# A change to a kernel

A Trainium2 kernel in raw Bass. Each change is traced through the code before it is run; then its result is given, and at the end why.

## The kernel

This version passes the check below.

~~~python
from contextlib import ExitStack
import concourse.bass as bass
from concourse import mybir
P = 128
F32 = mybir.dt.float32
F32R = mybir.dt.float32r
I32 = mybir.dt.int32
U32 = mybir.dt.uint32
ALU = mybir.AluOpType
ACT = mybir.ActivationFunctionType
SELECTED = 9
QUAD = 32
NJ = P // QUAD
PAIR = 2
GROUP = 4
EARLY = 2
PARTS = 3
DMA = 16
TURNED_BY = [1, 2, 3, 3, 4, 5, 6, 7, 8]
LAYER1_AFTER = {1: 0, 2: 1, 3: 2, 4: 3}
LAYER2_AFTER = {6: 0, 7: 1}
def feature_order(sizes):
    least = min(sizes)
    chosen = [t for t, v in enumerate(sizes) if v == least][:SELECTED]
    return [t for t in range(len(sizes)) if t not in chosen], chosen
def pair_order(F):
    blocks, pairs = [], []
    for k in range(1, (F + 1) // 2 + 1):
        f0 = F // 2 if k == (F + 1) // 2 else 0
        blocks.append(((F + 1) * f0 + k, F - 1 - f0))
        for f in range(f0, F - 1):
            a, b = divmod((F + 1) * f + k, F)
            pairs.append((min(a, b), max(a, b)))
    assert F % 2 == 1 and len(set(pairs)) == len(pairs) == F * (F - 1) // 2
    return blocks, pairs
def build_dlrm(nc, dense, ids_rows, ids_cols, gathered_tables, selected_tables, w1, b1, w2, b2, w3, out):
    B, D = dense.shape
    NG, NS = len(gathered_tables), len(selected_tables)
    R = 1 + NG
    F = R + NS
    N1, N2 = w1.shape[1], w2.shape[1]
    C1, C2 = N1 // P, N2 // P
    NPAIR = F * (F - 1) // 2
    COLS = PAIR * P
    TURNS = B // COLS
    QT = QUAD * PAIR
    HALF = QUAD // 2
    GROUPS = -(-R // GROUP)
    V = selected_tables[0].shape[0]
    VC = -(-V // P)
    VP = V // VC
    VH = VC // 2
    ZC = -(-NPAIR // P)
    ZP = NPAIR // ZC
    U = C1 + C2 + 1
    assert len(TURNED_BY) == NS and TURNED_BY[-1] < PAIR * GROUPS
    assert D == P and B == TURNS * COLS and V == VC * VP and VC == 2 * VH and 2 * NS % PARTS == 0 and NPAIR == ZC * ZP
    blocks, _ = pair_order(F)
    runs, at = [], 0
    for e0, n in blocks:
        while n:
            m = min(n, ZP - at % ZP)
            runs.append((e0, m, at // ZP, at % ZP))
            e0, n, at = e0 + m * (F + 1), n - m, at + m
    with ExitStack() as ctx:
        def sb(name, shape, dt=F32):
            return ctx.enter_context(nc.sbuf_tensor(name, shape, dt))
        def ps(name, shape):
            return ctx.enter_context(nc.psum_tensor(name, shape, F32))
        def sem(name):
            return ctx.enter_context(nc.semaphore(name))
        idx = sb("idx", [P, PAIR, NG], U32)
        rows_sb = sb("rows_sb", [P, PAIR, R, D])
        ids_sb = sb("ids_sb", [VP, NS, COLS], I32)
        row_ids = sb("row_ids", [VP, VC], I32)
        row_ids_f = sb("row_ids_f", [VP, VC])
        stage = sb("stage", [P, 2, VC * D])
        tab_hi = sb("tab_hi", [VP, NS, VC * D], F32R)
        tab_lo = sb("tab_lo", [VP, NS, VC * D], F32R)
        onehot = sb("onehot", [VP, PARTS, VH, COLS], F32R)
        xt = sb("xt", [P, PAIR, P, F])
        gram_sb = sb("gram_sb", [P, F, QT])
        z_sb = sb("z_sb", [ZP, ZC, COLS])
        z_hi = sb("z_hi", [ZP, ZC, COLS], F32R)
        z_lo = sb("z_lo", [ZP, ZC, COLS], F32R)
        x_sb = sb("x_sb", [P, COLS])
        x_hi = sb("x_hi", [P, COLS], F32R)
        x_lo = sb("x_lo", [P, COLS], F32R)
        w1z_hi = sb("w1z_hi", [ZP, ZC, C1, P], F32R)
        w1z_lo = sb("w1z_lo", [ZP, ZC, C1, P], F32R)
        w1x_hi = sb("w1x_hi", [P, C1, P], F32R)
        w1x_lo = sb("w1x_lo", [P, C1, P], F32R)
        w2_hi = sb("w2_hi", [P, C1, C2, P], F32R)
        w2_lo = sb("w2_lo", [P, C1, C2, P], F32R)
        w3_sb = sb("w3_sb", [P, C2])
        b1_sb = sb("b1_sb", [P, C1])
        b2_sb = sb("b2_sb", [P, C2])
        h1 = sb("h1", [P, 2, COLS])
        h1_hi = sb("h1_hi", [P, C1, COLS], F32R)
        h1_lo = sb("h1_lo", [P, C1, COLS], F32R)
        h2 = sb("h2", [P, C2, COLS])
        y_sb = sb("y_sb", [1, COLS])
        ones = sb("ones", [P, P])
        ident = sb("ident", [P, P])
        turn_ps = ps("turn_ps", [P, 2, 512])
        select_ps = ps("select_ps", [P, 2, 512])
        gram_ps = ps("gram_ps", [P, 2, 512])
        mlp_ps = ps("mlp_ps", [P, 2, 512])
        small_in = sem("small_in")
        stage_in = [sem("stage_in0"), sem("stage_in1")]
        hi_ready = sem("hi_ready")
        lo_ready = sem("lo_ready")
        w1s_ready = sem("w1s_ready")
        ones_ready = sem("ones_ready")
        ident_ready = sem("ident_ready")
        row_ids_ready = sem("row_ids_ready")
        row_ids_f_ready = sem("row_ids_f_ready")
        gram_cleared = sem("gram_cleared")
        idx_in = [sem(f"idx_in{a}") for a in range(PAIR)]
        dense_in = [sem(f"dense_in{a}") for a in range(PAIR)]
        ids_in = [sem("ids_in_early"), sem("ids_in_late")]
        gathered = [[sem(f"gathered{a}_{g}") for g in range(GROUPS)] for a in range(PAIR)]
        onehot_ready = sem("onehot_ready")
        onehot_used = sem("onehot_used")
        selected_copied = sem("selected_copied")
        turned = sem("turned")
        turned_copied = sem("turned_copied")
        gram_ready = sem("gram_ready")
        gram_copied = sem("gram_copied")
        z_out = sem("z_out")
        z_in = sem("z_in")
        z_split = sem("z_split")
        x_copied = sem("x_copied")
        x_split = sem("x_split")
        mlp_ready = sem("mlp_ready")
        mlp_copied = sem("mlp_copied")
        h1_hi_ready = sem("h1_hi_ready")
        h1_lo_ready = sem("h1_lo_ready")
        y_out = sem("y_out")
        z_dram = nc.dram_tensor("z_dram", (F * F, NJ, QT), F32, kind="Internal").ap()
        out_v = out.rearrange("(i a j q) o -> i j a (q o)", a=PAIR, j=NJ, q=QUAD)
        ids_v = ids_cols.rearrange("n (i b) -> i n b", b=COLS)
        xt_dense = xt[:, :, :, 0:1].rearrange("d a (j q) f -> d j a (q f)", j=NJ)
        def by_unit(ap, c):
            return ap.rearrange("d (p c) -> d c p", c=c)
        staged = [(selected_tables[k].rearrange("(p c) d -> p (c d)", c=VC), VP, VC * D,
                   tab_hi[:, k, :], tab_lo[:, k, :], None) for k in range(NS)]
        staged += [(w1[D + c * ZP:D + (c + 1) * ZP, :], ZP, N1, w1z_hi[:, c, :, :], w1z_lo[:, c, :, :], C1)
                   for c in range(ZC)]
        staged += [(w2[:, :].rearrange("(p c) n -> p (c n)", c=C1), P, C1 * N2, w2_hi, w2_lo, C2)]
        def staged_view(k):
            _, n, cols, _, _, units = staged[k]
            v = stage[0:n, k % 2, 0:cols]
            if k < NS:
                return v
            if k < NS + ZC:
                return v.rearrange("d (p c) -> d c p", c=units)
            return v.rearrange("d (k p c) -> d k c p", k=C1, c=units)
        NST = len(staged)
        w1s = stage[:, NST % 2, 0:N1]
        block = ctx.enter_context(nc.Block())
        @block.sync
        def _(sp):
            def load_rows(i, a, first):
                if not first:
                    sp.wait_ge(turned, (i - 1) * (PAIR * GROUPS) + GROUPS * (a + 1))
                    sp.nop(nofuse=True)
                sp.dma_start(idx[:, a, :], ids_rows[bass.ds(i * COLS + a * P, P), :].bitcast(U32)
                             ).then_inc(idx_in[a], DMA)
                sp.dma_start(rows_sb[:, a, 0, :], dense[bass.ds(i * COLS + a * P, P), :]).then_inc(dense_in[a], DMA)
            def load_ids(i, late, first):
                k0, k1 = (EARLY, NS) if late else (0, EARLY)
                if not first:
                    sp.wait_ge(onehot_ready, (i - 1) * (2 * NS) + 2 * k1)
                    sp.nop(nofuse=True)
                sp.dma_start(ids_sb[:, k0:k1, :], ids_v[bass.ds(i, 1), k0:k1, :].to_broadcast([VP, k1 - k0, COLS])
                             ).then_inc(ids_in[late], DMA)
            def move_z(i, first):
                sp.wait_ge(gram_copied, (i + 1) * (2 * PAIR))
                sp.nop(nofuse=True)
                if not first:
                    sp.wait_ge(z_in, i * (DMA * len(runs)))
                    sp.nop(nofuse=True)
                for j in range(NJ):
                    sp.dma_start(z_dram[:, j, :].rearrange("(f g) q -> f g q", g=F),
                                 gram_sb[j * QUAD:j * QUAD + F, :, :]).then_inc(z_out, DMA)
                sp.wait_ge(z_out, (i + 1) * (DMA * NJ))
                sp.nop(nofuse=True)
                if not first:
                    sp.wait_ge(z_split, i * 2)
                    sp.nop(nofuse=True)
                for e0, n, c, p0 in runs:
                    sp.dma_start(z_sb[p0:p0 + n, c, :],
                                 z_dram[e0:e0 + (n - 1) * (F + 1) + 1:F + 1, :, :].rearrange("e j q -> e (j q)")
                                 ).then_inc(z_in, DMA)
            def store_y(i):
                sp.wait_ge(mlp_copied, (i + 1) * U)
                sp.nop(nofuse=True)
                sp.dma_start(out_v[bass.ds(i, 1)], y_sb[0:1, :].rearrange("o (j a q) -> o j a q", j=NJ, a=PAIR)
                             ).then_inc(y_out, DMA)
            def load_staged(k):
                if k >= 2:
                    sp.wait_ge(lo_ready, k - 1)
                src, n, cols = staged[k][:3]
                sp.dma_start(stage[0:n, k % 2, 0:cols], src).then_inc(stage_in[k % 2], DMA)
            def ahead(i):
                load_ids(i, 0, False)
                load_rows(i, 0, False)
                load_ids(i, 1, False)
                load_rows(i, 1, False)
            load_rows(0, 0, True)
            load_staged(0)
            load_ids(0, 0, True)
            load_staged(1)
            load_ids(0, 1, True)
            load_rows(0, 1, True)
            for k in range(2, NS + 2):
                load_staged(k)
            sp.dma_start(w3_sb[:, :], w3.rearrange("(p c) o -> p (c o)", c=C2)).then_inc(small_in, DMA)
            sp.dma_start(b1_sb[:, :], b1.rearrange("(p c) -> p c", c=C1)).then_inc(small_in, DMA)
            sp.dma_start(b2_sb[:, :], b2.rearrange("(p c) -> p c", c=C2)).then_inc(small_in, DMA)
            ahead(1)
            for k in range(NS + 2, NST):
                load_staged(k)
            sp.wait_ge(lo_ready, NST - 1)
            for h, r0 in enumerate((0, D + NPAIR)):
                sp.dma_start(stage[:, NST % 2, h * N1:(h + 1) * N1], w1[r0:r0 + D, :]).then_inc(stage_in[NST % 2], DMA)
            move_z(0, True)
            ahead(2)
            move_z(1, False)
            with sp.Fori(2, TURNS - 1) as i:
                ahead(i + 1)
                store_y(i - 2)
                move_z(i, False)
            store_y(TURNS - 3)
            move_z(TURNS - 1, False)
            store_y(TURNS - 2)
            store_y(TURNS - 1)
            sp.wait_ge(y_out, TURNS * DMA)
        @block.gpsimd
        def _(gp):
            def gather(i, a, first):
                gp.wait_ge(idx_in[a], (i + 1) * DMA)
                for g in range(GROUPS):
                    if not first:
                        gp.wait_ge(turned, (i - 1) * (PAIR * GROUPS) + a * GROUPS + g + 1)
                        gp.nop(nofuse=True)
                    for f in range(max(g * GROUP, 1), min((g + 1) * GROUP, R)):
                        gp.indirect_dma_start(
                            out=rows_sb[:, a, f, :], out_offset=None, in_=gathered_tables[f - 1],
                            in_offset=bass.IndirectOffsetOnAxis(ap=idx[:, a, f - 1:f], axis=0)
                        ).then_inc(gathered[a][g], DMA)
            gp.iota(row_ids[:, :], pattern=[[1, VC]], base=0, channel_multiplier=VC).then_inc(row_ids_ready, 1)
            gp.memset(ones[:, :], 1.0).then_inc(ones_ready, 1)
            gp.wait_ge(ones_ready, 1)
            gp.affine_select(ident[:, :], ones[:, :], pattern=[[-1, P]], compare_op=ALU.is_equal, fill=0.0,
                             base=0, channel_multiplier=1).then_inc(ident_ready, 1)
            for a in range(PAIR):
                gather(0, a, True)
            with gp.Fori(1, TURNS) as i:
                for a in range(PAIR):
                    gather(i, a, False)
        @block.scalar
        def _(act):
            def copy_selected(i, k):
                act.wait_ge(onehot_used, i * (2 * NS) + 2 * k + 2)
                act.copy(xt[:, :, :, R + k:R + k + 1].rearrange("d a p f -> d a (p f)"),
                         select_ps[:, k % 2, 0:COLS].rearrange("d (a p) -> d a p", a=PAIR)
                         ).then_inc(selected_copied, 1)
            def copy_turned(i, t, first):
                a, g = t // GROUPS, t % GROUPS
                if t == 0 and not first:
                    act.wait_ge(x_copied, i)
                n = min(GROUP, R - g * GROUP)
                act.wait_ge(turned, i * (PAIR * GROUPS) + t + 1)
                act.copy(xt[:, a, :, g * GROUP:g * GROUP + n].rearrange("d p f -> d f p"),
                         turn_ps[:, t % 2, 0:n * P].rearrange("d (f p) -> d f p", p=P)).then_inc(turned_copied, 1)
            def layer1(i, u, first):
                act.wait_ge(mlp_ready, i * U + u + 1)
                if not (first and u < 2):
                    act.wait_ge(h1_lo_ready, i * C1 + u - 1)
                act.activation(h1[:, u % 2, :], mlp_ps[:, u % 2, 0:COLS], ACT.Relu, bias=b1_sb[:, u:u + 1]
                               ).then_inc(mlp_copied, 1)
                act.wait_ge(mlp_copied, i * U + u + 1)
                act.copy(h1_hi[:, u, :], h1[:, u % 2, :]).then_inc(h1_hi_ready, 1)
            def layer2(i, c):
                act.wait_ge(mlp_ready, i * U + C1 + c + 1)
                act.activation(h2[:, c, :], mlp_ps[:, (C1 + c) % 2, 0:COLS], ACT.Relu, bias=b2_sb[:, c:c + 1]
                               ).then_inc(mlp_copied, 1)
            def result(i, first):
                act.wait_ge(mlp_ready, (i + 1) * U)
                if not first:
                    act.wait_ge(y_out, i * DMA)
                act.copy(y_sb[0:1, :], mlp_ps[0:1, (U - 1) % 2, 0:COLS]).then_inc(mlp_copied, 1)
            def pair(i, first, mlp, first_mlp):
                done = 0
                for k in range(NS):
                    if first:
                        split_hi(k + 1)
                    copy_selected(i, k)
                    for t in range(done, TURNED_BY[k]):
                        copy_turned(i, t, first)
                    done = TURNED_BY[k]
                    if mlp and k in LAYER1_AFTER:
                        layer1(i - 2, LAYER1_AFTER[k], first_mlp)
                    if mlp and k in LAYER2_AFTER:
                        layer2(i - 2, LAYER2_AFTER[k])
                for t in range(done, PAIR * GROUPS - 1):
                    copy_turned(i, t, first)
                if mlp:
                    result(i - 2, first_mlp)
                copy_turned(i, PAIR * GROUPS - 1, first)
            def mlp(i):
                for u in range(C1):
                    layer1(i, u, False)
                for c in range(C2):
                    layer2(i, c)
                result(i, False)
            def split_hi(k):
                act.wait_ge(stage_in[k % 2], (k // 2 + 1) * DMA)
                act.copy(staged[k][3][:], staged_view(k)).then_inc(hi_ready, 1)
            split_hi(0)
            pair(0, True, False, False)
            for k in range(NS + 1, NST):
                split_hi(k)
            act.wait_ge(w1s_ready, 1)
            act.copy(w1x_hi[:, :, :], by_unit(w1s, C1)).then_inc(hi_ready, 1)
            act.wait_ge(small_in, 3 * DMA)
            pair(1, False, False, False)
            pair(2, False, True, True)
            with act.Fori(3, TURNS) as i:
                pair(i, False, True, False)
            mlp(TURNS - 2)
            mlp(TURNS - 1)
        @block.vector
        def _(dve):
            def split_lo(k):
                dve.wait_ge(hi_ready, k + 1)
                dve.tensor_tensor(staged[k][4][:], staged_view(k), staged[k][3][:].bitcast(F32), ALU.subtract
                                  ).then_inc(lo_ready, 1)
            def make_onehot(i, n, first):
                k, h = n // 2, n % 2
                if h == 0 and k in (0, EARLY):
                    dve.wait_ge(ids_in[k // EARLY], (i + 1) * DMA)
                if not (first and n < PARTS):
                    dve.wait_ge(onehot_used, i * (2 * NS) + n + 1 - PARTS)
                for c in range(VH):
                    ins = dve.tensor_scalar(onehot[:, n % PARTS, c, :], ids_sb[:, k, :],
                                            row_ids_f[:, h * VH + c:h * VH + c + 1], None, ALU.is_equal)
                ins.then_inc(onehot_ready, 1)
            def copy_grams(i, a, first):
                if a == 0 and not first:
                    dve.wait_ge(z_out, i * (DMA * NJ))
                for b in range(2):
                    dve.wait_ge(gram_ready, i * (2 * PAIR) + 2 * a + b + 1)
                    q0 = a * QUAD + b * HALF
                    dve.tensor_copy(gram_sb[:, :, q0:q0 + HALF],
                                    gram_ps[:, b, 0:HALF * F].rearrange("p (q g) -> p g q", g=F)
                                    ).then_inc(gram_copied, 1)
            def copy_x(i, first):
                dve.wait_ge(turned_copied, (i + 1) * (PAIR * GROUPS))
                if not first:
                    dve.wait_ge(x_split, i * 2)
                dve.tensor_copy(x_sb[:, :].rearrange("d (j a q) -> d j a q", j=NJ, a=PAIR), xt_dense
                                ).then_inc(x_copied, 1)
            def split(i, first):
                dve.wait_ge(z_in, (i + 1) * (DMA * len(runs)))
                dve.wait_ge(x_copied, i + 1)
                if not first:
                    dve.wait_ge(mlp_ready, (i - 1) * U + C1)
                dve.tensor_copy(z_hi[:, :, :], z_sb[:, :, :]).then_inc(z_split, 1)
                dve.tensor_copy(x_hi[:, :], x_sb[:, :]).then_inc(x_split, 1)
                dve.wait_ge(z_split, 2 * i + 1)
                dve.tensor_tensor(z_lo[:, :, :], z_sb[:, :, :], z_hi[:, :, :].bitcast(F32), ALU.subtract
                                  ).then_inc(z_split, 1)
                dve.wait_ge(x_split, 2 * i + 1)
                dve.tensor_tensor(x_lo[:, :], x_sb[:, :], x_hi[:, :].bitcast(F32), ALU.subtract
                                  ).then_inc(x_split, 1)
            def split_h1(i, u):
                dve.wait_ge(h1_hi_ready, i * C1 + u + 1)
                dve.tensor_tensor(h1_lo[:, u, :], h1[:, u % 2, :], h1_hi[:, u, :].bitcast(F32), ALU.subtract
                                  ).then_inc(h1_lo_ready, 1)
            def pair(i, first, last):
                for n in range(PARTS, 2 * NS):
                    make_onehot(i, n, False)
                    if n % 2 and n // 2 - 1 in LAYER1_AFTER and not first:
                        split_h1(i - 2, LAYER1_AFTER[n // 2 - 1])
                split(i - 1, first)
                if not last:
                    for n in range(PARTS):
                        make_onehot(i + 1, n, False)
                copy_grams(i, 0, False)
                copy_grams(i, 1, False)
                copy_x(i, False)
            for b in range(2):
                dve.memset(gram_ps[:, b, 0:HALF * F], 0.0).then_inc(gram_cleared, 1)
            dve.wait_ge(row_ids_ready, 1)
            dve.tensor_copy(row_ids_f[:, :], row_ids[:, :]).then_inc(row_ids_f_ready, 1)
            dve.wait_ge(row_ids_f_ready, 1)
            for k in range(NS):
                split_lo(k)
                for h in range(2):
                    make_onehot(0, 2 * k + h, True)
            for n in range(PARTS):
                make_onehot(1, n, False)
            copy_grams(0, 0, True)
            for k in range(NS, NS + 1):
                split_lo(k)
            copy_grams(0, 1, True)
            for k in range(NS + 1, NST):
                split_lo(k)
            dve.wait_ge(stage_in[NST % 2], (NST // 2 + 2) * DMA)
            dve.tensor_tensor(w1s, w1s, stage[:, NST % 2, N1:2 * N1], ALU.add
                              ).then_inc(w1s_ready, 1)
            dve.wait_ge(hi_ready, NST + 1)
            dve.tensor_tensor(w1x_lo[:, :, :], by_unit(w1s, C1), w1x_hi[:, :, :].bitcast(F32), ALU.subtract
                              ).then_inc(lo_ready, 1)
            copy_x(0, True)
            pair(1, True, False)
            with dve.Fori(2, TURNS - 1) as i:
                pair(i, False, False)
            pair(TURNS - 1, False, True)
            for u in range(C1):
                split_h1(TURNS - 2, u)
            split(TURNS - 1, False)
            for u in range(C1):
                split_h1(TURNS - 1, u)
        @block.tensor
        def _(pe):
            def select(i, k, first):
                if first:
                    pe.wait_ge(lo_ready, k + 1)
                if not (first and k < 2):
                    pe.wait_ge(selected_copied, i * NS + max(k - 1, 0))
                for h in range(2):
                    n = 2 * k + h
                    pe.wait_ge(onehot_ready, i * (2 * NS) + n + 1)
                    for c in range(VH):
                        for tab in (tab_hi, tab_lo):
                            c0 = (h * VH + c) * D
                            mm = pe.matmul(select_ps[:, k % 2, 0:COLS], tab[:, k, c0:c0 + D],
                                           onehot[:, n % PARTS, c, :],
                                           start=(c0 == 0 and tab is tab_hi),
                                           stop=(c0 == (VC - 1) * D and tab is tab_lo))
                    mm.then_inc(onehot_used, 1)
            def turn(i, t, first):
                a, g = t // GROUPS, t % GROUPS
                if g == 0:
                    pe.wait_ge(dense_in[a], (i + 1) * DMA)
                n = min(GROUP, R - g * GROUP)
                pe.wait_ge(gathered[a][g], (i + 1) * (DMA * (n - 1 if g == 0 else n)))
                if not (first and t < 2):
                    pe.wait_ge(turned_copied, i * (PAIR * GROUPS) + t - 1)
                for m in range(n):
                    mm = pe.transpose(turn_ps[:, t % 2, m * P:(m + 1) * P],
                                      rows_sb[:, a, g * GROUP + m, :], ident[:, :])
                mm.then_inc(turned, 1)
            def grams(i, a, first):
                pe.wait_ge(turned_copied, i * (PAIR * GROUPS) + (a + 1) * GROUPS)
                pe.wait_ge(selected_copied, (i + 1) * NS)
                for b in range(2):
                    if not (first and a == 0):
                        pe.wait_ge(gram_copied, i * (2 * PAIR) + 2 * a + b - 1)
                    for q in range(HALF):
                        for j in range(NJ):
                            p = j * QUAD + b * HALF + q
                            mm = pe.matmul(gram_ps[j * QUAD:j * QUAD + F, b, q * F:(q + 1) * F],
                                           xt[:, a, p, :], xt[:, a, p, :], start=True, stop=True,
                                           tile_position=(0, j * QUAD))
                    mm.then_inc(gram_ready, 1)
            def layer1(i, u, first):
                if u == 0:
                    pe.wait_ge(z_split, (i + 1) * 2)
                    pe.wait_ge(x_split, (i + 1) * 2)
                if not (first and u < 2):
                    pe.wait_ge(mlp_copied, i * U + max(u - 1, 0))
                o = mlp_ps[:, u % 2, 0:COLS]
                for c in range(ZC):
                    for n, (w, z) in enumerate(((w1z_hi, z_hi), (w1z_hi, z_lo), (w1z_lo, z_hi))):
                        pe.matmul(o, w[:, c, u, :], z[:, c, :], start=(c == 0 and n == 0), stop=False)
                for n, (w, x) in enumerate(((w1x_hi, x_hi), (w1x_hi, x_lo), (w1x_lo, x_hi))):
                    mm = pe.matmul(o, w[:, u, :], x[:, :], start=False, stop=(n == 2))
                mm.then_inc(mlp_ready, 1)
            def layer2(i, m):
                if m == 0:
                    pe.wait_ge(h1_lo_ready, (i + 1) * C1)
                u = C1 + m
                pe.wait_ge(mlp_copied, i * U + u - 1)
                for c in range(C1):
                    for n, (w, h) in enumerate(((w2_hi, h1_hi), (w2_hi, h1_lo), (w2_lo, h1_hi))):
                        mm = pe.matmul(mlp_ps[:, u % 2, 0:COLS], w[:, c, m, :], h[:, c, :],
                                       start=(c == 0 and n == 0), stop=(c == C1 - 1 and n == 2))
                mm.then_inc(mlp_ready, 1)
            def result(i):
                pe.wait_ge(mlp_copied, i * U + U - 1)
                for c in range(C2):
                    mm = pe.matmul(mlp_ps[0:1, (U - 1) % 2, 0:COLS], w3_sb[:, c:c + 1], h2[:, c, :],
                                   start=(c == 0), stop=(c == C2 - 1))
                mm.then_inc(mlp_ready, 1)
            def pair(i, first, mlp, first_mlp):
                done = 0
                for k in range(NS):
                    select(i, k, first)
                    for t in range(done, TURNED_BY[k]):
                        turn(i, t, first)
                    done = TURNED_BY[k]
                    if mlp and k in LAYER1_AFTER:
                        layer1(i - 2, LAYER1_AFTER[k], first_mlp)
                    if mlp and k in LAYER2_AFTER:
                        layer2(i - 2, LAYER2_AFTER[k])
                grams(i, 0, first)
                for t in range(done, PAIR * GROUPS - 1):
                    turn(i, t, first)
                if mlp:
                    result(i - 2)
                turn(i, PAIR * GROUPS - 1, first)
                grams(i, 1, first)
            def mlp(i):
                for u in range(C1):
                    layer1(i, u, False)
                for m in range(C2):
                    layer2(i, m)
                result(i)
            pe.wait_ge(ident_ready, 1)
            pe.wait_ge(gram_cleared, 2)
            pair(0, True, False, False)
            pair(1, False, False, False)
            pe.wait_ge(lo_ready, NST + 1)
            pe.wait_ge(small_in, 3 * DMA)
            pair(2, False, True, True)
            with pe.Fori(3, TURNS) as i:
                pair(i, False, True, False)
            mlp(TURNS - 2)
            mlp(TURNS - 1)
def kernel(**inputs):
    import numpy as np
    import concourse.bacc as bacc
    from concourse.bass_utils import run_bass_kernel_spmd as run
    B, NT = inputs["ids"].shape
    D = inputs["r_dense_features"].shape[1]
    rows, chosen = feature_order([inputs[f"tbl_{t}"].shape[0] for t in range(NT)])
    feature = [0] + [t + 1 for t in rows + chosen]
    F = NT + 1
    where = {}
    for a in range(F):
        for b in range(a + 1, F):
            where[a, b] = D + len(where)
    _, pairs = pair_order(F)
    order = [where[min(feature[a], feature[b]), max(feature[a], feature[b])] for a, b in pairs]
    w1 = inputs["W_top1"]
    order = list(range(D)) + order + list(range(D + len(order), w1.shape[0]))
    ids = np.asarray(inputs["ids"])
    given = {"dense": inputs["r_dense_features"], "ids_rows": ids[:, rows], "ids_cols": ids[:, chosen].T,
             "w1": np.asarray(w1)[order], "b1": inputs["b_top1"], "w2": inputs["W_top2"],
             "b2": inputs["b_top2"], "w3": inputs["W_top3"]}
    given.update({f"tbl_{t}": inputs[f"tbl_{t}"] for t in range(NT)})
    nc = bacc.Bacc("TRN2", target_bir_lowering=False, num_devices=1)
    arrays, aps = {}, {}
    for name, a in given.items():
        a = np.ascontiguousarray(a)
        arrays["in_" + name] = a
        aps[name] = nc.dram_tensor("in_" + name, a.shape, mybir.dt.from_np(a.dtype), kind="ExternalInput").ap()
    out = nc.dram_tensor("out", (B, 1), F32, kind="ExternalOutput").ap()
    build_dlrm(nc, aps["dense"], aps["ids_rows"], aps["ids_cols"], [aps[f"tbl_{t}"] for t in rows],
               [aps[f"tbl_{t}"] for t in chosen], aps["w1"], aps["b1"], aps["w2"], aps["b2"], aps["w3"], out)
    r = run(nc, [arrays], core_ids=[0])
    return r.results[0]["out"]
~~~

## The check

Each version is built for the chip and then run in the instruction-level simulator with its race detector on. The run must end, and the outputs must be finite and agree with the reference within bounds. A version can fail by a data race, a semaphore race, a deadlock, NaN or inf, wrong values, a read of memory that it has not written, or a refusal by the build. The simulator fills memory that was never written with NaN and refuses most reads of bytes that still belong to an earlier tile.

## Change 1, to the kernel above

~~~diff
--- before.py
+++ after.py
@@ -13,8 +13,8 @@
 NJ = P // QUAD
 PAIR = 2
 GROUP = 4
-EARLY = 2
-PARTS = 3
+EARLY = 3
+PARTS = 6
 DMA = 16
 TURNED_BY = [1, 2, 3, 3, 4, 5, 6, 7, 8]
 LAYER1_AFTER = {1: 0, 2: 1, 3: 2, 4: 3}
@@ -75,15 +75,18 @@
         row_ids = sb("row_ids", [VP, VC], I32)
         row_ids_f = sb("row_ids_f", [VP, VC])
         stage = sb("stage", [P, 2, VC * D])
+        late = sb("late", [P, ZC + 1 + 2 + C2, COLS])
+        z_sb = late[0:ZP, 0:ZC, :]
+        x_sb = late[:, ZC, :]
+        h1 = late[:, ZC + 1:ZC + 3, :]
+        h2 = late[:, ZC + 3:ZC + 3 + C2, :]
         tab_hi = sb("tab_hi", [VP, NS, VC * D], F32R)
         tab_lo = sb("tab_lo", [VP, NS, VC * D], F32R)
         onehot = sb("onehot", [VP, PARTS, VH, COLS], F32R)
         xt = sb("xt", [P, PAIR, P, F])
         gram_sb = sb("gram_sb", [P, F, QT])
-        z_sb = sb("z_sb", [ZP, ZC, COLS])
         z_hi = sb("z_hi", [ZP, ZC, COLS], F32R)
         z_lo = sb("z_lo", [ZP, ZC, COLS], F32R)
-        x_sb = sb("x_sb", [P, COLS])
         x_hi = sb("x_hi", [P, COLS], F32R)
         x_lo = sb("x_lo", [P, COLS], F32R)
         w1z_hi = sb("w1z_hi", [ZP, ZC, C1, P], F32R)
@@ -95,10 +98,8 @@
         w3_sb = sb("w3_sb", [P, C2])
         b1_sb = sb("b1_sb", [P, C1])
         b2_sb = sb("b2_sb", [P, C2])
-        h1 = sb("h1", [P, 2, COLS])
         h1_hi = sb("h1_hi", [P, C1, COLS], F32R)
         h1_lo = sb("h1_lo", [P, C1, COLS], F32R)
-        h2 = sb("h2", [P, C2, COLS])
         y_sb = sb("y_sb", [1, COLS])
         ones = sb("ones", [P, P])
         ident = sb("ident", [P, P])
@@ -297,6 +298,11 @@
                 for k in range(NS):
                     if first:
                         split_hi(k + 1)
+                    elif not mlp and NS + 1 + k < NST:
+                        split_hi(NS + 1 + k)
+                    elif not mlp and NS + 1 + k == NST:
+                        act.wait_ge(w1s_ready, 1)
+                        act.copy(w1x_hi[:, :, :], by_unit(w1s, C1)).then_inc(hi_ready, 1)
                     copy_selected(i, k)
                     for t in range(done, TURNED_BY[k]):
                         copy_turned(i, t, first)
@@ -305,11 +311,10 @@
                         layer1(i - 2, LAYER1_AFTER[k], first_mlp)
                     if mlp and k in LAYER2_AFTER:
                         layer2(i - 2, LAYER2_AFTER[k])
-                for t in range(done, PAIR * GROUPS - 1):
+                for t in range(done, PAIR * GROUPS):
                     copy_turned(i, t, first)
                 if mlp:
                     result(i - 2, first_mlp)
-                copy_turned(i, PAIR * GROUPS - 1, first)
             def mlp(i):
                 for u in range(C1):
                     layer1(i, u, False)
@@ -321,12 +326,8 @@
                 act.copy(staged[k][3][:], staged_view(k)).then_inc(hi_ready, 1)
             split_hi(0)
             pair(0, True, False, False)
-            for k in range(NS + 1, NST):
-                split_hi(k)
-            act.wait_ge(w1s_ready, 1)
-            act.copy(w1x_hi[:, :, :], by_unit(w1s, C1)).then_inc(hi_ready, 1)
+            pair(1, False, False, False)
             act.wait_ge(small_in, 3 * DMA)
-            pair(1, False, False, False)
             pair(2, False, True, True)
             with act.Fori(3, TURNS) as i:
                 pair(i, False, True, False)
@@ -361,7 +362,7 @@
                 dve.wait_ge(turned_copied, (i + 1) * (PAIR * GROUPS))
                 if not first:
                     dve.wait_ge(x_split, i * 2)
-                dve.tensor_copy(x_sb[:, :].rearrange("d (j a q) -> d j a q", j=NJ, a=PAIR), xt_dense
+                dve.tensor_copy(x_sb.rearrange("d (j a q) -> d j a q", j=NJ, a=PAIR), xt_dense
                                 ).then_inc(x_copied, 1)
             def split(i, first):
                 dve.wait_ge(z_in, (i + 1) * (DMA * len(runs)))
@@ -369,22 +370,36 @@
                 if not first:
                     dve.wait_ge(mlp_ready, (i - 1) * U + C1)
                 dve.tensor_copy(z_hi[:, :, :], z_sb[:, :, :]).then_inc(z_split, 1)
-                dve.tensor_copy(x_hi[:, :], x_sb[:, :]).then_inc(x_split, 1)
+                dve.tensor_copy(x_hi[:, :], x_sb).then_inc(x_split, 1)
                 dve.wait_ge(z_split, 2 * i + 1)
                 dve.tensor_tensor(z_lo[:, :, :], z_sb[:, :, :], z_hi[:, :, :].bitcast(F32), ALU.subtract
                                   ).then_inc(z_split, 1)
                 dve.wait_ge(x_split, 2 * i + 1)
-                dve.tensor_tensor(x_lo[:, :], x_sb[:, :], x_hi[:, :].bitcast(F32), ALU.subtract
+                dve.tensor_tensor(x_lo[:, :], x_sb, x_hi[:, :].bitcast(F32), ALU.subtract
                                   ).then_inc(x_split, 1)
             def split_h1(i, u):
                 dve.wait_ge(h1_hi_ready, i * C1 + u + 1)
                 dve.tensor_tensor(h1_lo[:, u, :], h1[:, u % 2, :], h1_hi[:, u, :].bitcast(F32), ALU.subtract
                                   ).then_inc(h1_lo_ready, 1)
+            def split_weights(m):
+                k = NS + m
+                if k < NST:
+                    split_lo(k)
+                elif k == NST:
+                    dve.wait_ge(stage_in[NST % 2], (NST // 2 + 2) * DMA)
+                    dve.tensor_tensor(w1s, w1s, stage[:, NST % 2, N1:2 * N1], ALU.add).then_inc(w1s_ready, 1)
+                elif k == NST + 1:
+                    dve.wait_ge(hi_ready, NST + 1)
+                    dve.tensor_tensor(w1x_lo[:, :, :], by_unit(w1s, C1), w1x_hi[:, :, :].bitcast(F32), ALU.subtract
+                                      ).then_inc(lo_ready, 1)
             def pair(i, first, last):
                 for n in range(PARTS, 2 * NS):
                     make_onehot(i, n, False)
-                    if n % 2 and n // 2 - 1 in LAYER1_AFTER and not first:
-                        split_h1(i - 2, LAYER1_AFTER[n // 2 - 1])
+                    k = (n - 1 - PARTS) // 2
+                    if n % 2 and k in LAYER1_AFTER and not first:
+                        split_h1(i - 2, LAYER1_AFTER[k])
+                    if n % 2 and first:
+                        split_weights((n - PARTS) // 2)
                 split(i - 1, first)
                 if not last:
                     for n in range(PARTS):
@@ -404,17 +419,7 @@
             for n in range(PARTS):
                 make_onehot(1, n, False)
             copy_grams(0, 0, True)
-            for k in range(NS, NS + 1):
-                split_lo(k)
             copy_grams(0, 1, True)
-            for k in range(NS + 1, NST):
-                split_lo(k)
-            dve.wait_ge(stage_in[NST % 2], (NST // 2 + 2) * DMA)
-            dve.tensor_tensor(w1s, w1s, stage[:, NST % 2, N1:2 * N1], ALU.add
-                              ).then_inc(w1s_ready, 1)
-            dve.wait_ge(hi_ready, NST + 1)
-            dve.tensor_tensor(w1x_lo[:, :, :], by_unit(w1s, C1), w1x_hi[:, :, :].bitcast(F32), ALU.subtract
-                              ).then_inc(lo_ready, 1)
             copy_x(0, True)
             pair(1, True, False)
             with dve.Fori(2, TURNS - 1) as i:
@@ -509,11 +514,10 @@
                     if mlp and k in LAYER2_AFTER:
                         layer2(i - 2, LAYER2_AFTER[k])
                 grams(i, 0, first)
-                for t in range(done, PAIR * GROUPS - 1):
+                for t in range(done, PAIR * GROUPS):
                     turn(i, t, first)
                 if mlp:
                     result(i - 2)
-                turn(i, PAIR * GROUPS - 1, first)
                 grams(i, 1, first)
             def mlp(i):
                 for u in range(C1):
@@ -554,7 +558,7 @@
              "w1": np.asarray(w1)[order], "b1": inputs["b_top1"], "w2": inputs["W_top2"],
              "b2": inputs["b_top2"], "w3": inputs["W_top3"]}
     given.update({f"tbl_{t}": inputs[f"tbl_{t}"] for t in range(NT)})
-    nc = bacc.Bacc("TRN2", target_bir_lowering=False, num_devices=1)
+    nc = bacc.Bacc("TRN2", target_bir_lowering=False, num_devices=1, dynamic_dma_scratch_size=8192)
     arrays, aps = {}, {}
     for name, a in given.items():
         a = np.ascontiguousarray(a)
~~~

### Trace

1. Hunks in diff order.
- `EARLY` 2→3, `PARTS` 3→6: the `ids_sb` split, the `onehot` slots, and the waits on `onehot_used`, `onehot_ready` and `ids_in`.
- One tensor `late` replaces `z_sb`, `x_sb`, `h1`, `h2`, which become views of it.
- ACT `pair`: the weight `split_hi` calls move into `pair(1)`; the last `copy_turned` precedes `result`; the `small_in` wait moves after `pair(1)`.
- DVE: `x_sb` operands are written as an AP; `split_weights` runs inside `pair(1)`; the `split_h1` slots shift; the prologue splits are removed.
- PE `pair`: `turn` 9 moves before `result`.
- `dynamic_dma_scratch_size=8192` is passed to Bacc.

2. Sizes. `LAYER1_AFTER` has four units and `LAYER2_AFTER` two, so C1=4, C2=2, U=7. Input shapes are not printed. Taking 26 tables gives F=27, NG=17, R=18, GROUPS=5, NPAIR=351, ZC=3, ZP=117, NST=13. `stage` must hold 2·N1=1024 columns, so VC is at least 8; 8 is assumed. The assertion `2 * NS % PARTS == 0` gives 18%6=0.

3. Does SBUF hold it? Bytes per partition: idx 136, rows_sb 18432, ids_sb 9216, row ids 64, stage 8192, late 8·256·4=8192, tables 73728, onehot 6·4·256·4=24576, xt 27648, gram_sb 6912, z hi/lo 6144, x hi/lo 2048, w1z 12288, w1x 4096, w2 8192, w3 and biases 32, h1 hi/lo 8192, y_sb 1024, ones and ident 1024. The sum is 220136. The Trainium skill's SBUF page gives 224 KiB active less the descriptor scratch; with scratch cut to 8192 that is 221184. About 1048 bytes remain, and rounding the small tensors to 32 bytes costs under 100. With the old 16384 scratch it would not fit, so that argument is needed. How the builder treats a smaller ring under the gathers is not printed.

4. Do the views overlap? z is rows 0..2, x row 3, h1 rows 4..5, h2 rows 6..7 of eight. They are disjoint, and 8192 bytes equals 3072+1024+2048+2048 before. All start at partition 0. The parameter `late` of `load_ids` shadows the tensor only there, where the tensor is not used. The first reads still follow their writers: z after `z_in`, x after `x_copied`, h1 and h2 after `mlp_copied`.

5. `onehot` with six slots. `make_onehot(i, n)` waits `onehot_used >= 18i+n-5`, so part n-6, the old owner of slot n%6, has been read. Since 18 is a multiple of 6, the slots line up across turns: `make_onehot(1, 0)` waits 13, meaning part 12 of turn 0, slot 0. Part 5 waits 18. PE's selects are not stopped by anything DVE does later in turn 0, since all its parts are already made.

6. `ids_sb`. Parts 0..5 made ahead use k=0..2, exactly the early load. `k in (0, EARLY)` waits `ids_in[0]` at k=0 and `ids_in[1]` at k=3, which is n=6, the first part of DVE `pair`. The early reload of turn i+1 waits `onehot_ready` 18i+6, and the late one 18i+18. DVE asks for early turn i+1 after all 18 parts of turn i, so SP is free to issue it. No wait points backwards.

7. `split_h1` slots. k=(n-7)//2 gives n=9,11,13,15 → k=1,2,3,4, so all four units are split once. Can ACT and DVE block each other? ACT `layer1` u=2, after k=3, needs unit 0 split, at n=9. Part 9 needs `onehot_used` 18i+4, that is select 1, which is already done. u=3 needs unit 1, at n=11, needing select 2 and ACT's work after k=2. Unit 3, at n=15, needs part 9 used: select 4, whose wait is `selected_copied` 9i+3, met by ACT's k=2. PE `layer2` after k=6 needs all four units; select 6 uses parts 12 and 13, made before n=15. The chain advances.

8. `split_weights` in DVE `pair(1)`: odd n=7,9,11,13,15,17 gives m=0..5, so `split_lo(9)`..`split_lo(12)`, then the w1 sum, then `w1x_lo`. All of the removed work is present once, in the same order. ACT `pair(1)`: k=0,1,2 give `split_hi(10)`, 11, 12, and k=3 gives 13==NST, the `w1x_hi` copy. `split_hi(9)` remains in `pair(0)`.

9. Could that prologue deadlock? SP issues load 10 after `lo_ready` 9, from turn 0. `split_lo(9)` at n=7 needs `hi_ready` 10, already there, and `onehot_used` 20, from select(1,0). SP then loads 11 (`lo_ready` 10), so ACT k=1 passes. At n=9 `onehot_used` 22 comes from select(1,1), and `hi_ready` 11 from ACT k=0; `lo_ready` 11 releases load 12 and ACT k=2. `split_lo(11)` at n=11 needs `hi_ready` 12, from ACT k=1; `lo_ready` 12 releases the two w1 loads. `split_lo(12)` at n=13 needs 13, from ACT k=2.

10. The sharp point: ACT at k=3 waits `w1s_ready` before `copy_selected(1,3)`, while DVE produces it at n=15. Part 15 needs `onehot_used` 28, thus select(1,4), which waits `selected_copied` 9+3=12. Nine from turn 0 plus k=0,1,2 make exactly 12, so PE passes. No turn lies between select 3 and select 4, because `TURNED_BY[3]` is 3; turns 0..2 need at most `turned_copied` 11, and ACT has copied turn 0 by then. DVE then waits `stage_in[1]` 128: six staged loads (1,3,5,7,9,11) and two w1 loads make 8·16. It closes with exactly enough slack. At n=17 `hi_ready` is 14, `lo_ready` becomes 14, and PE waits for it only after `pair(1)`.

11. Staging overwrite: the w1 loads reuse slot 1 after `lo_ready` 12, hence after `split_lo(11)` and its `hi_ready`. Slot 0 holds 12 untouched. ACT's w1x copy and DVE's subtraction only read `w1s`.

12. The SP side: `ahead(1)` precedes load 11 and needs `onehot_ready` 18 and `turned` 10, both from turn 0. `move_z(0)` follows the w1 loads and needs `gram_copied` 4, from before DVE `pair(1)`. DVE `split(0)` waits its `z_in` after n=17, when SP has been released. `ahead(2)` early needs `onehot_ready` 24, also met.

13. Turn 9 before `result`: `turn` waits `turned_copied` 10i+8, given by copy 7. ACT copies 8 and 9, then waits `mlp_ready`; PE issues turns 8 and 9, then `result`. The orders match. `turn_ps` and `mlp_ps` are separate banks. `grams(i,1)` waits `turned_copied` 10i+10. ACT `result` needs `y_out` from the previous store, issued in SP's previous trip.

14. `small_in` is waited before `pair(2)` on ACT, and the first bias read is there. `xt` reuse is still guarded: `copy_turned` t=0 waits `x_copied` and `turned`, and PE matmuls complete in program order, so the prior grams have read it. DVE's `x_copied` 1 precedes `pair(1)`.

15. Weighing: no certain fault was found. The riskiest new access is ACT's `w1s` read at k=3, closed by `act.wait_ge(w1s_ready, 1)` and kept live by `selected_copied` 12. The residual risk is space or the smaller DMA scratch. The forecast is that the version passes.

Verdict before the run: it passes the check (chance of passing: 82 in 100).

### Result

The version passed the check.

## Why change 1 passed

A near version deadlocked:

~~~text
DeadlockException: Deadlock detected!
simulate(): machine quiescent with 18 timeline(s) still parked — deadlock:
  core 0 I-1382: parked on SemWait { wait: SyncWait { sync_type: semaphore, id: 128, ant_name: Some("onehot_used"), wait_mode: sem_ge_reg, wait_value: None, wait_reg: Some("DVE_tmp_1379") }, receive_overhead_ns: 7 }
  core 0 I-212: parked on SemWait { wait: SyncWait { sync_type: semaphore, id: 130, ant_name: Some("turned"), wait_mode: sem_ge_reg, wait_value: None, wait_reg: Some("SP_tmp_209") }, receive_overhead_ns: 0 }
[cut]
~~~

From that version to this one:

~~~diff
--- before.py
+++ after.py
@@ -14,5 +14,5 @@
 PAIR = 2
 GROUP = 4
-EARLY = 2
+EARLY = 3
 PARTS = 6
 DMA = 16
@@ -396,6 +396,7 @@
                 for n in range(PARTS, 2 * NS):
                     make_onehot(i, n, False)
-                    if n % 2 and n // 2 - 1 in LAYER1_AFTER and not first:
-                        split_h1(i - 2, LAYER1_AFTER[n // 2 - 1])
+                    k = (n - 1 - PARTS) // 2
+                    if n % 2 and k in LAYER1_AFTER and not first:
+                        split_h1(i - 2, LAYER1_AFTER[k])
                     if n % 2 and first:
                         split_weights((n - PARTS) // 2)
~~~

With `PARTS` at 6, the first loop of DVE's `pair` makes only parts 6 to 17, so its odd steps are n=7, 9, 11, 13, 15 and 17. `LAYER1_AFTER` needs four splits per turn. The new `k = (n - 1 - PARTS) // 2` gives k=1, 2, 3, 4 at n=9, 11, 13, 15: units 0 to 3, once each. `layer2` then gets its `pe.wait_ge(h1_lo_ready, (i + 1) * C1)`.

The near version tested `n // 2 - 1`. Key 1 would need n=5, outside `range(PARTS, 2 * NS)`, so unit 0 was never split in `pair`. With C1=4, `h1_lo_ready` rose by three. At turn 2, PE would stop before `layer2`, after select 6 and six turns of the pair.

`onehot_used` is then 36+14=50. DVE stops ahead at `make_onehot(3, 2)`, which wants 51. `turned` is 26, while SP's `load_rows(3, 1)` wants 30. These are likely the parked waits on `DVE_tmp_1379` and `SP_tmp_209`; the printed part does not show PE's wait.

The rule is from the code: the increments per turn must equal what the wait counts. `EARLY` 2 to 3 does not explain the deadlock: with 2, SP's late load is still released by `onehot_ready` after part 17. That setting alone was not run.

On a chip. No chip run of this version is shown, and a pass in the simulator leaves that open.

The trace in hindsight. The forecast was right. Step 7 decided it: it listed n=9, 11, 13, 15 against k=1 to 4 and followed the chain to `layer2`. Steps 2 and 3 rested on unprinted shapes, among them 26 tables and VC=8; the sum of 220136 bytes recounts correctly under them. The pass settles that the build accepts the space and the smaller DMA scratch, and that the `w1s_ready` chain of step 10 ends in the simulator.

To carry over. When the run-ahead depth of a loop changes, list the iterations that remain and check that side work keyed to the iteration number still runs once for every unit its consumer's semaphore wait counts.
